# A change to a kernel

A Trainium2 kernel in Tile. Each change is traced through the code before it is run; then its result is given, and at the end why.

## The inputs

From the reference program:

~~~python
kernel_name = 'mk_cond_resid_d2_seqx_r4_52c477'
_drawn_inputs = setup_inputs
def setup_inputs(seed: int=0):
    np.random.seed(seed)
    _w = jnp.asarray
    def _rec_inputs():
        import jax
        import jax.numpy as jnp
        _rk = jax.random.key(seed)
        x = -0.000125 + 0.9999 * jax.random.normal(jax.random.fold_in(_rk, 1), (8, 256, 1024), jnp.float32)
        _lenS = 256 - jax.random.randint(jax.random.fold_in(_rk, 7), (8,), 0, max(1, 256 // 4) + 1, jnp.int32)
        _lenS2 = 256 - jax.random.randint(jax.random.fold_in(_rk, 8), (8,), 0, max(1, 256 // 4) + 1, jnp.int32)
        itok_B_0_7 = jax.random.randint(jax.random.fold_in(_rk, 11), (8,), 0, 8, jnp.int32)
        itok_B_0_15 = jax.random.randint(jax.random.fold_in(_rk, 12), (8,), 0, 16, jnp.int32)
        return (x, itok_B_0_7, itok_B_0_15)
    x, itok_B_0_7, itok_B_0_15 = _rec_inputs()
    def _L0_cond_setup():
        import jax, jax.numpy as jnp
        import numpy as np
        TOP_K = 2
        LANG_BIAS = 5.0
        SCALING = 32.0 / 16.0
        LANGUAGE_PAD_ID = -1
        key = jax.random.key(seed)
        ks = jax.random.split(key, 6)
        B, T, D, O, E, R = (4, 512, 1024, 1024, 8, 16)
        x = jax.random.normal(ks[0], (B, T, D), dtype=jnp.float32)
        language_ids = jax.random.randint(ks[1], (B,), 0, E).astype(jnp.int64)
        W = jax.random.normal(ks[2], (O, D), dtype=jnp.float32) * (1.0 / np.sqrt(D))
        Wr = jax.random.normal(ks[3], (E, D), dtype=jnp.float32) * (1.0 / np.sqrt(D))
        A = jax.random.normal(ks[4], (E, R, D), dtype=jnp.float32) * (1.0 / np.sqrt(D))
        Bm = jax.random.normal(ks[5], (O, R), dtype=jnp.float32) * 0.0
        Bm = jnp.broadcast_to(Bm, (E, O, R)) + jax.random.normal(ks[5], (E, O, R), dtype=jnp.float32) * 0.02
        return {'x': x, 'language_ids': language_ids, 'W': W, 'Wr': Wr, 'A': A, 'B': Bm}
    _L0_cond_all = _L0_cond_setup()
    _L0_cond_in = {k: v for k, v in _L0_cond_all.items() if k in ('W', 'Wr', 'A', 'B')}
    del _L0_cond_all
    def _L1_cond_setup():
        import jax, jax.numpy as jnp
        import numpy as np
        MAX_LORAS = 16
        IN, OUT = (1024, 1024)
        B, S = (8, 512)
        key = jax.random.key(seed)
        k1, k2, k3 = jax.random.split(key, 3)
        x = jax.random.normal(k1, (B, S, IN), dtype=jnp.float32)
        adapter_ids = jax.random.randint(k2, (B,), 0, MAX_LORAS)
        weight = jax.random.normal(k3, (MAX_LORAS, OUT, IN), dtype=jnp.float32) * 0.02
        return {'x': x, 'adapter_ids': adapter_ids, 'weight': weight}
    _L1_cond_all = _L1_cond_setup()
    _L1_cond_in = {k: v for k, v in _L1_cond_all.items() if k in ('weight',)}
    del _L1_cond_all
    return {'x': x, 'itok_B_0_7': itok_B_0_7, 'itok_B_0_15': itok_B_0_15, 'L0_cond_W': _L0_cond_in['W'], 'L0_cond_Wr': _L0_cond_in['Wr'], 'L0_cond_A': _L0_cond_in['A'], 'L0_cond_B': _L0_cond_in['B'], 'L1_cond_weight': _L1_cond_in['weight']}
def setup_inputs(seed=0):
    import zlib
    import numpy as np
    out = dict(_drawn_inputs(seed))
    spreads = {}
    factors = {'L0_cond_Wr': 4.977}
    for name, (base, spread) in spreads.items():
        noise = np.random.default_rng([zlib.crc32(name.encode()), seed]).standard_normal(out[name].shape)
        drawn = base * np.exp(spread * noise) if base else spread * noise
        out[name] = jnp.asarray(drawn.astype(out[name].dtype))
    for name, factor in factors.items():
        out[name] = (out[name] * factor).astype(out[name].dtype)
    return out
~~~

## The kernel

This version passes the check below.

~~~python
from contextlib import ExitStack
import concourse.bass as bass
import concourse.tile as tile
from concourse import mybir
from concourse.bass import ts
from concourse.masks import make_identity
from concourse._compat import with_exitstack
F32 = mybir.dt.float32
I32 = mybir.dt.int32
AF = mybir.ActivationFunctionType
ALU = mybir.AluOpType
AX = mybir.AxisListType
PSUM = bass.MemoryType.PSUM
P = 128
NE = 8
LANG_BIAS = 5.0
SCALING = 2.0
NEG = -3.0e38
WARM = 6
@with_exitstack
def kernel_body(
    ctx: ExitStack,
    tc: tile.TileContext,
    xT: bass.AP,
    lang: bass.AP,
    adapt: bass.AP,
    w11T: bass.AP,
    wT: bass.AP,
    awT: bass.AP,
    bT: bass.AP,
    w1: bass.AP,
    out: bass.AP,
):
    nc = tc.nc
    D = O = 1024
    E = NE
    ER = awT.shape[2] - E
    EA = ER + E
    R = ER // E
    NB = lang.shape[1]
    NAD = w1.shape[0]
    S = 256
    KC = D // P
    KH = KC // 2
    TH = NB * S // 2
    TQ = TH // 2
    OG = O // 2
    OQ = OG // 2
    C = TH // P
    CQ = C // 2
    SH = S // 2
    const = ctx.enter_context(tc.tile_pool(name="const", bufs=1))
    blocks = ctx.enter_context(tc.tile_pool(name="blocks", bufs=1))
    sub1 = ctx.enter_context(tc.tile_pool(name="sub1", bufs=1))
    sub2 = ctx.enter_context(tc.tile_pool(name="sub2", bufs=2))
    sub3 = ctx.enter_context(tc.tile_pool(name="sub3", bufs=1))
    psum = ctx.enter_context(tc.tile_pool(name="psum", bufs=1, space=PSUM))
    IJ = ("11", "12", "21", "22")
    xb = {ij: blocks.tile([P, KH, TH], F32, name=f"x{ij}") for ij in IJ}
    yb = {ij: blocks.tile([P, KH, TH], F32, name=f"y{ij}") for ij in IJ}
    wb = {ij: blocks.tile([P, KH, OG], F32, name=f"w{ij}") for ij in IJ}
    def flat(blk):
        return blk.rearrange("p k n -> p (k n)")
    def pair(name, n):
        return psum.tile([P, 2, TQ], F32, name=name, tag=f"pair{n}")
    def single(name, n):
        return psum.tile([P, TQ], F32, name=name, tag=f"single{n}")
    def halves(pair_):
        return [pair_[:, v, :] for v in range(2)]
    def singles(name):
        return [single(f"{name}{v}", v) for v in range(2)]
    role = [0, 1, 2]
    def roles(name):
        a, x, b = role
        role[:] = [x, b, a]
        return lambda which: pair(f"{which}_{name}", dict(A=a, X=x, B=b)[which])
    def yq(ij):
        return flat(yb[ij]).rearrange("p (q m n) -> p q m n", q=4, m=2)
    def xk(k, j, c):
        return xb[f"{k // KH + 1}{j+1}"][:, k % KH, c * TQ : (c + 1) * TQ]
    aw_sb = flat(yb["12"])[:, : KC * EA].rearrange("p (k e) -> p k e", k=KC)
    hT = [flat(yb["22"])[:, j * C * ER : (j + 1) * C * ER].rearrange("p (c e) -> p c e", c=C) for j in range(2)]
    small = {}
    def rtile(shape, tag):
        if tag not in small:
            n = 1
            for s in shape[1:]:
                n *= s
            at = small.get(None, KC * EA)
            small[None] = at + n
            t = flat(yb["12"])[:, at : at + n]
            small[tag] = t if len(shape) == 2 else t.rearrange("p (c e) -> p c e", c=shape[1])
        return small[tag]
    b_sb = const.tile([ER, O], F32, name="b_sb")
    ids = const.tile([1, 2, NB], I32, name="ids")
    def load_x(queue, i, j, c, k0, k1):
        queue.dma_start(
            xb[f"{i+1}{j+1}"][:, k0:k1, c * TQ : (c + 1) * TQ], xT[i, j, c, k0:k1].rearrange("k p n -> p k n")
        )
    def load_w(i, j):
        nc.sync.dma_start(wb[f"{i+1}{j+1}"], wT[2 * i + j - 1])
    def load_w11(queue, h, k0, k1):
        queue.dma_start(
            wb["11"][:, k0:k1, h * OQ : (h + 1) * OQ], w11T[h, k0:k1].rearrange("k p n -> p k n")
        )
    def load_aw(queue, k0, k1):
        queue.dma_start(aw_sb[:, k0:k1, :], awT[k0:k1].rearrange("k p e -> p k e"))
    load_w11(nc.scalar, 0, 2, 3)
    load_x(nc.sync, 0, 0, 0, 2, 3)
    load_aw(nc.scalar, 2, 4)
    load_x(nc.sync, 0, 0, 0, 3, 4)
    load_w11(nc.scalar, 0, 3, 4)
    load_x(nc.sync, 0, 0, 0, 0, 1)
    load_w11(nc.scalar, 0, 0, 2)
    load_x(nc.sync, 0, 0, 0, 1, 2)
    load_aw(nc.scalar, 0, 2)
    load_w11(nc.sync, 1, 0, 4)
    load_x(nc.sync, 0, 0, 1, 0, 2)
    load_x(nc.sync, 0, 0, 1, 2, 4)
    load_aw(nc.sync, 4, 8)
    load_x(nc.sync, 1, 0, 0, 0, 4)
    load_x(nc.sync, 1, 0, 1, 0, 4)
    load_x(nc.sync, 0, 1, 0, 0, 4)
    load_x(nc.sync, 1, 1, 0, 0, 4)
    load_x(nc.sync, 0, 1, 1, 0, 4)
    load_x(nc.sync, 1, 1, 1, 0, 4)
    load_w(0, 1)
    nc.sync.dma_start(b_sb, bT)
    load_w(1, 1)
    load_w(1, 0)
    ident = const.tile([P, P], F32, name="ident")
    make_identity(nc, ident)
    desc_i = const.tile([P, E], I32, name="desc_i")
    nc.gpsimd.iota(desc_i, pattern=[[-1, E]], base=E, channel_multiplier=0)
    ecol_i = const.tile([P, E], I32, name="ecol_i")
    nc.gpsimd.iota(ecol_i, pattern=[[1, E]], base=0, channel_multiplier=0)
    desc = const.tile([P, E], F32, name="desc")
    nc.vector.tensor_copy(desc, desc_i)
    ecol = const.tile([P, E], F32, name="ecol")
    nc.vector.tensor_copy(ecol, ecol_i)
    nc.gpsimd.dma_start(ids[:, 0, :], lang)
    nc.gpsimd.dma_start(ids[:, 1, :], adapt)
    ids_f = const.tile([1, 2 * NB], F32, name="ids_f")
    bias = const.tile([P, NB, E], F32, name="bias")
    aid_i = const.tile([1, NB], I32, name="aid_i")
    ones = const.tile([1, P], F32, name="ones")
    nc.vector.memset(ones, 1.0)
    def use_ids(wide):
        nc.vector.tensor_tensor(
            bias,
            wide.unsqueeze(2).to_broadcast([P, NB, E]),
            ecol.unsqueeze(1).to_broadcast([P, NB, E]),
            ALU.is_equal,
        )
        nc.vector.tensor_scalar(bias, bias, LANG_BIAS, None, ALU.mult)
    def use_adapter_ids():
        nc.vector.tensor_copy(ids_f, ids.rearrange("o t b -> o (t b)"))
        wrap = const.tile([1, NB], F32, name="wrap")
        nc.vector.tensor_scalar(wrap, ids_f[:, NB:], 0.0, float(NAD), ALU.is_lt, ALU.mult)
        nc.vector.tensor_tensor(wrap, ids_f[:, NB:], wrap, ALU.add)
        nc.vector.tensor_scalar(aid_i, wrap, 0.0, float(NAD - 1), ALU.max, ALU.min)
    def copy(out_, x, scale=1.0):
        if scale == 1.0:
            nc.scalar.copy(out_, x)
        else:
            nc.scalar.activation(out_, x, AF.Copy, scale=scale)
    def tt(out_, x, y, op):
        nc.vector.tensor_tensor(out_, x, y, op)
    def add(out_, x, y):
        tt(out_, x, y, ALU.add)
    def minus(out_, x, y):
        tt(out_, x, y, ALU.subtract)
    def add_identity(blk, k0=0, k1=KH):
        d = bass.AP(blk.tensor, blk.offset + k0 * (OG + P), [blk.ap[0], [OG + P, k1 - k0], [1, P]])
        add(d, d, ident.unsqueeze(1).to_broadcast([P, k1 - k0, P]))
    hg = [const.tile([ER, 2, TQ], F32, name=f"hg{j}") for j in range(2)]
    lg = [rtile([P, C, E], f"lg{j}") for j in range(2)]
    gate8 = {}
    projected = {}
    def project(j, c, banks=None, some=range(KC), first=True, last=True):
        if first:
            projected[j, c] = banks
        ps = projected[j, c]
        for k in some:
            for r in range(CQ):
                v, u = divmod(r, 2)
                nc.tensor.matmul(
                    ps[v][:, u * EA : (u + 1) * EA],
                    lhsT=xk(k, j, c)[:, ts(r, P)],
                    rhs=aw_sb[:, k, :],
                    start=(first and k == some[0] and u == 0),
                    stop=(last and k == some[-1]),
                    skip_group_check=True,
                )
    def take(j, c):
        ps = projected[j, c]
        b0 = (2 * j + c) * (CQ // 2)
        for v in range(2):
            two = slice(c * CQ + 2 * v, c * CQ + 2 * v + 2)
            h = ps[v][:, : 2 * EA].rearrange("p (u e) -> p u e", u=2)
            add(lg[j][:, two, :], h[:, :, ER:], bias[:, b0 + v, :].unsqueeze(1).to_broadcast([P, 2, E]))
            nc.scalar.copy(hT[j][:, two, :], h[:, :, :ER])
    def first_max(src, j, n):
        m = rtile([P, C], f"m{n}")
        place = rtile([P, C, E], f"place{n}")
        first = rtile([P, C], f"first{n}")
        hot = rtile([P, C, E], f"hot{n}")
        wide = [P, C, E]
        return m, hot, [
            lambda: nc.vector.tensor_reduce(m, src, AX.X, ALU.max),
            lambda: tt(place, src, m.unsqueeze(2).to_broadcast(wide), ALU.is_equal),
            lambda: tt(place, place, desc.unsqueeze(1).to_broadcast(wide), ALU.mult),
            lambda: nc.vector.tensor_reduce(first, place, AX.X, ALU.max),
            lambda: tt(hot, place, first.unsqueeze(2).to_broadcast(wide), ALU.is_equal),
        ]
    def gating(j):
        m1, hot1, ops1 = first_max(lg[j], j, 1)
        rest = rtile([P, C, E], "rest")
        m2, hot2, ops2 = first_max(rest, j, 2)
        dm = rtile([P, C], "dm")
        ex = rtile([P, C], "ex")
        den = rtile([P, C], "den")
        g1 = rtile([P, C], "g1")
        g2 = rtile([P, C], "g2")
        wide = [P, C, E]
        def onto_h():
            h = hT[j].rearrange("p c (e r) -> p (c e) r", r=R)
            g = hot1.rearrange("p c e -> p (c e)").unsqueeze(2).to_broadcast([P, C * E, R])
            tt(h, h, g, ALU.mult)
        ops = ops1 + [
            lambda: nc.vector.scalar_tensor_tensor(rest, hot1, NEG, lg[j], ALU.mult, ALU.add)
        ] + ops2 + [
            lambda: minus(dm, m2, m1),
            lambda: nc.scalar.activation(ex, dm, AF.Exp),
            lambda: nc.vector.tensor_scalar(den, ex, 1.0, None, ALU.add),
            lambda: nc.vector.reciprocal(g1, den),
            lambda: nc.vector.tensor_scalar(g1, g1, SCALING, None, ALU.mult),
            lambda: tt(g2, g1, ex, ALU.mult),
            lambda: tt(hot1, hot1, g1.unsqueeze(2).to_broadcast(wide), ALU.mult),
            lambda: tt(hot2, hot2, g2.unsqueeze(2).to_broadcast(wide), ALU.mult),
            lambda: add(hot1, hot1, hot2),
        ]
        return [(0.26, f) for f in ops] + [(us(2 * TQ), onto_h)]
    def turn(j, banks):
        for n in range(C):
            nc.tensor.transpose(banks[n // CQ][:, ts(n % CQ, P)], hT[j][:, n, :], ident)
        for c, ps_g in enumerate(banks):
            copy(hg[j][:, c, :], ps_g, -1.0 if j else 1.0)
    bdiff = const.tile([ER, OG + 3 * OQ], F32, name="bdiff")
    def b_differences():
        minus(bdiff[:, :OG], b_sb[:, :OG], b_sb[:, OG:])
        for n, x in enumerate((b_sb[:, :OG], b_sb[:, OG:], bdiff[:, :OG])):
            minus(bdiff[:, OG + n * OQ : OG + (n + 1) * OQ], x[:, :OQ], x[:, OQ:])
    def b_part(rows):
        x = (b_sb[:, :OG], b_sb[:, OG:], bdiff[:, :OG])[rows]
        return x[:, :OQ], x[:, OQ:], bdiff[:, OG + rows * OQ : OG + (rows + 1) * OQ]
    now = {"pe": 0.0, "dve": 0.0}
    events = {}
    queue = []
    done = {}
    hold = [""]
    def us(n):
        return (n + 66) / 960
    def vec(t, fn, key=None):
        fn()
        now["dve"] += t
        done[key] = now["dve"] + 0.1
    def event(name, later=0.0):
        events[name] = now["pe"] + later
    def free(q):
        return max((events[w] for w in q[1]), default=0.0) if all(w in events for w in q[1]) else None
    def ahead(until):
        while now["dve"] < until:
            may = [
                (t, i)
                for i, t in enumerate(map(free, queue))
                if t is not None and t < until and queue[i][2][0] in (hold[0] or queue[i][2][0])
            ]
            ready = [i for t, i in may if t <= now["dve"]]
            if ready:
                t, _, key, fn = queue.pop(ready[0])
                vec(t, fn, key)
            elif may:
                now["dve"] = min(may)[0]
            else:
                return
    def force(key):
        if key not in done:
            n = [q[2] for q in queue].index(key)
            for q in [q for q in queue[: n + 1] if free(q) is not None]:
                queue.remove(q)
                now["dve"] = max(now["dve"], free(q))
                vec(q[0], q[3], q[2])
        assert key in done, key
        now["pe"] = max(now["pe"], done[key] + 0.1)
    def after(t, fn, key=None):
        ahead(now["pe"])
        now["dve"] = max(now["dve"], now["pe"] + 0.2)
        vec(t, fn, key)
    def block_sums(fn, out_, x, y, n, what=(), name=None):
        w = KH // n
        cut = lambda t, c: t[:, c * w : (c + 1) * w, :]
        size = out_.shape[2] * w
        return [
            (us(size), what, f"{name}{c}", lambda c=c: fn(cut(out_, c), cut(x, c), cut(y, c))) for c in range(n)
        ]
    def w_sum(fn, out_, x, y, what=(), name=None):
        return block_sums(fn, wb[out_], wb[x], wb[y], 2, what, name)
    subs = {}
    NQ = TQ // 2
    spare = lambda at, n: flat(xb["11"])[:, at : at + n]
    def third(key, leaf, lhs, rhs, place, what):
        ra = lambda i, j: lhs()[:, j, ts(i, P)]
        rb = lambda i, j: rhs()[:, i, ts(j, NQ)]
        n0, n1 = slice(0, NQ), slice(NQ, TQ)
        t, own = {}, {}
        at = {"r13": 0, "r2": P, "r4": 2 * P, "q13": 3 * P, "q2": 3 * P + NQ, "q4": 3 * P + 2 * NQ}
        me = f"{key}:L{leaf}"
        def op(name, tag, fn, x, y, what):
            width = P if name[0] == "r" else NQ
            def run():
                if place == 0:
                    t[name] = sub3.tile([P, width], F32, name=f"{name}_{key}{leaf}", tag=tag)
                elif place == 3:
                    t[name] = flat(yb["12"])[:, 2048 + at[tag] : 2048 + at[tag] + width]
                else:
                    t[name] = spare(1536 + (place - 1) * 1152 + at[tag], width)
                fn(t[name], *(t[v] if isinstance(v, str) else v() for v in (x, y)))
            return us(width), what, f"{me}.{name}", run
        A, B = (lambda i, j: lambda: ra(i, j)), (lambda i, j: lambda: rb(i, j))
        ops = [
            op("r1", "r13", add, A(1, 0), A(1, 1), what),
            op("q1", "q13", minus, B(0, 1), B(0, 0), what),
            op("r2", "r2", minus, "r1", A(0, 0), what),
            op("q2", "q2", minus, B(1, 1), "q1", what),
            op("r4", "r4", minus, A(0, 1), "r2", what),
            op("q4", "q4", minus, B(1, 0), "q2", what),
        ]
        ops3 = [
            op("r3", "r13", minus, A(0, 0), A(1, 0), (f"{me}.5",)),
            op("q3", "q13", minus, B(1, 1), B(0, 1), (f"{me}.5",)),
        ]
        def piece(n, acc=None, banks=None, fresh=False):
            if n in (1, 5):
                own[n] = (single(f"P{n}_{key}{leaf}", n // 5) if banks is None else banks[n // 5])[:, n0]
            for x in {3: ("r4",), 4: ("q4",), 5: ("r1", "q1"), 6: ("r2", "q2", "P1"), 7: ("r3", "q3", "P6")}.get(n, ()):
                force(f"{me}.{x}")
            out_, l, r = {
                1: lambda: (own[1], ra(0, 0), rb(0, 0)),
                2: lambda: (acc[:, 0, n0], ra(0, 1), rb(1, 0)),
                3: lambda: (acc[:, 0, n1], t["r4"], rb(1, 1)),
                4: lambda: (acc[:, 1, n0], ra(1, 1), t["q4"]),
                5: lambda: (own[5], t["r1"], t["q1"]),
                6: lambda: (own[1], t["r2"], t["q2"]),
                7: lambda: (own[1], t["r3"], t["q3"]),
            }[n]()
            nc.tensor.matmul(out_, lhsT=l, rhs=r, start=(n in (1, 5) or fresh and n in (2, 4)), stop=True, skip_group_check=True)
            now["pe"] += 0.432
            event(f"{me}.{n}", 0.2)
        def take(n, dest, base=None, sub=False):
            cut = lambda v: {1: v[:, 0, n0], 6: v[:, 0, n1], 5: v[:, :, n1]}[n]
            if n == 7:
                cut = lambda v: v[:, 1, :].rearrange("p (j n) -> p j n", j=2)
            src = own[5 if n == 5 else 1]
            if n in (5, 7):
                src = src.unsqueeze(1).to_broadcast([P, 2, NQ])
            evict(NQ if n in (1, 6) else TQ, cut(dest), src, None if base is None else cut(base), f"{me}.P{n}", sub)
        return ops, ops3, piece, take
    def make_subs(key, w, x, leaves=(), what=(), last=(), place=0, early=False):
        before = (f"{last}:P7",) if last else ()
        leaf2 = what + ((f"{last}:L2.7",) if last else ())
        def a(i, j):
            return wb[w][:, 2 * j : 2 * j + 2, i * OQ : (i + 1) * OQ]
        def b(i, j):
            return xb[x][:, 2 * i : 2 * i + 2, j * TQ : (j + 1) * TQ]
        t = {}
        def op(name, fn, x, y, what):
            pool = sub2 if name[1] == "2" else sub1
            width = OQ if name[0] == "s" else TQ
            def run():
                if place and name[1] == "1":
                    at = 0 if name[0] == "s" else 512
                    t[name] = spare(at, 2 * width).rearrange("p (k n) -> p k n", k=2)
                else:
                    t[name] = pool.tile([P, 2, width], F32, name=f"{name}_{key}", tag=name)
                fn(t[name], *(t[v] if isinstance(v, str) else v for v in (x, y)))
            return us(2 * width), what, f"{key}.{name}", run
        late = [
            (us(2 * OQ), (f"{key}:P6",), f"{key}.s4", lambda: minus(t["s2"], a(0, 1), t["s2"])),
            (us(2 * TQ), (f"{key}:P6",), f"{key}.t4", lambda: minus(t["t2"], b(1, 0), t["t2"])),
        ]
        deep = {}
        if 2 in leaves:
            deep[2] = third(key, 2, lambda: a(0, 1), lambda: b(1, 0), 0, leaf2)
        if 3 in leaves:
            deep[3] = third(key, 3, lambda: t["s2"], lambda: b(1, 1), 1, (f"{key}:P6",))
        if 4 in leaves:
            deep[4] = third(key, 4, lambda: a(1, 1), lambda: t["t2"], 3 if early else 2, (f"{key}:P6",))
        subs[key] = (a, b, t, late, deep)
        return [
            op("s1", add, a(1, 0), a(1, 1), what),
            op("t1", minus, b(0, 1), b(0, 0), what),
            op("s2", minus, "s1", a(0, 0), what),
            op("t2", minus, b(1, 1), "t1", what),
        ] + (deep[2][0] if 2 in leaves else []) + [
            op("s3", minus, a(0, 0), a(1, 0), what + before),
            op("t3", minus, b(1, 1), b(0, 1), what + before),
        ]
    def evict(n, dest, acc, base=None, key=None, sub=False):
        if base is None:
            copy(dest, acc, -1.0 if sub else 1.0)
            done[key] = now["pe"] + us(n) + 0.2
        else:
            after(us(n), lambda: minus(dest, base, acc) if sub else add(dest, acc, base), key)
    def multiply(up=None, tokens=None):
        def mm(acc, lhs, rhs, first=False, rows=None, c=0, part=(0, 1), ms=(0, 1), need=()):
            for key in need:
                force(key)
            steps = [(lhs[:, k, ts(m, P)], rhs[:, k, :], m) for k in part for m in ms] if part else []
            if up is not None and rows is not None:
                steps += [(up[rows][:, ts(m, P)], hg[tokens][:, c, :], m) for m in ms]
            for i, (l, r, m) in enumerate(steps):
                nc.tensor.matmul(
                    acc[:, m, :],
                    lhsT=l,
                    rhs=r,
                    start=(first and i < len(ms)),
                    stop=(i >= len(steps) - len(ms)),
                    skip_group_check=True,
                )
                now["pe"] += 0.859
        return mm
    def opening(key, dest):
        idle = pair("idle", 2)
        for i in range(WARM):
            nc.tensor.matmul(idle[:, 0, :P], lhsT=ident, rhs=ident, start=True, stop=True)
        mm = multiply()
        ops = make_subs(key, "11", "11")
        sums_of = [ops[i][3] for i in range(6)]
        a, b, t, late, _ = subs.pop(key)
        X = pair(f"X_{key}", 0)
        A = pair(f"A_{key}", 1)
        add_identity(wb["11"], 0, 2)
        mm(X, a(0, 1), b(1, 0), True, part=(0,))
        project(0, 0, singles("ps_h_0_0"), (2,), last=False)
        mm(X, a(0, 1), b(1, 0), part=(1,))
        nc.scalar.copy(dest[:, 0], X)
        project(0, 0, None, (3,), False, False)
        mm(A, a(0, 0), b(0, 0), True, part=(0,))
        project(0, 0, None, (0,), False, False)
        mm(A, a(0, 0), b(0, 0), part=(1,))
        project(0, 0, None, (1,), False, False)
        use_adapter_ids()
        add_identity(wb["11"], 2, 4)
        for f in sums_of[:4]:
            f()
        q1, q2, q3 = (dest[:, q] for q in (1, 2, 3))
        ops, ops3, piece, out = third(key, 5, lambda: t["s1"], lambda: t["t1"], 0, ())
        for o in ops[:2]:
            vec(o[0], o[3], o[2])
        add(dest[:, 0], A, dest[:, 0])
        wide = pair("ids_wide", 2)[:, 0, :NB]
        nc.tensor.matmul(wide, lhsT=ones, rhs=ids_f[:, :NB], start=True, stop=True)
        use_ids(wide)
        own = halves(pair(f"P5_{key}", 0))
        B = pair(f"B_{key}", 2)
        def both(n):
            out(n, q3)
            out(n, q1)
        def add_B(q):
            for m, n in ((0, 2 * NQ), (1, NQ)):
                add(q[:, m, :n], B[:, m, :n], q[:, m, :n])
        piece(1, banks=own)
        piece(5, banks=own)
        both(1)
        mm(A, t["s2"], t["t2"])
        event(f"{key}:P6")
        for o in ops[2:]:
            vec(o[0], o[3], o[2])
        for f in sums_of[4:]:
            f()
        for o in ops3:
            vec(o[0], o[3], o[2])
        late[0][3]()
        next_leaf = third(key, 3, lambda: t["s2"], lambda: b(1, 1), 3, ())
        for o in next_leaf[0]:
            vec(o[0], o[3], o[2])
        late[1][3]()
        piece(6)
        both(6)
        for n in (2, 3, 4):
            piece(n, B, fresh=True)
        project(0, 0, None, (KH,), False, False)
        piece(7)
        both(7)
        add(q1, A, q1)
        for q in (q3, q1):
            out(5, q, q)
        add_B(q3)
        project(0, 0, None, range(KH + 1, KC), False)
        take(0, 0)
        ops, ops3, piece, out = next_leaf
        mm(A, t["s3"], t["t3"])
        add(dest[:, 3], A, dest[:, 3])
        quarter = halves(pair("ps_h_0_1", 0))
        chunk = lambda k: project(0, 1, quarter, (k,), k == 0, k == KC - 1)
        chunk(0)
        piece(1)
        out(1, q1, q1)
        piece(5)
        for o in ops3:
            vec(o[0], o[3], o[2])
        chunk(1)
        piece(6)
        out(6, q1, q1)
        next_leaf = third(key, 4, lambda: a(1, 1), lambda: t["t2"], 0, ())
        for o in next_leaf[0]:
            vec(o[0], o[3], o[2])
        chunk(2)
        for n in (2, 3, 4):
            piece(n, B)
        chunk(3)
        piece(7)
        out(7, q1, q1)
        last_out = out
        ops, ops3, piece, out = next_leaf
        last_out(5, q1, q1)
        add_B(q1)
        chunk(4)
        chunk(5)
        piece(1)
        out(1, q2)
        piece(5)
        for o in ops3:
            vec(o[0], o[3], o[2])
        chunk(6)
        piece(6)
        out(6, q2)
        for n in (2, 3, 4):
            piece(n, A)
        chunk(7)
        piece(7)
        out(7, q2)
        add_identity(wb["22"])
        for f in w_sum(minus, "21", "22", "21"):
            f[3]()
        b_differences()
        out(5, q2, q2)
        add(q2, A, q2)
    def product(key, base, dest, lora=None, tokens=None, sub=False, joined=None, between=None):
        a, b, t, late, deep = subs.pop(key)
        mm = multiply(dict(zip("01d", b_part(lora))) if lora is not None else None, tokens)
        new = roles(key)
        old = [base[:, q] if base is not None else None for q in range(4)]
        at = [dest[:, q] for q in range(4)]
        K = lambda *names: [f"{key}.{n}" for n in names]
        def put(q, acc, more=False, name=None):
            evict(2 * TQ, at[q], acc, at[q] if more else old[q], f"{key}.{name}", sub)
        def join(q):
            if joined is not None:
                y, x = joined
                nc.gpsimd.dma_start(y[:, q], x[:, q], accum_op=ALU.add)
                events[f"{key}:join{q}"] = now["dve"] + 8.0
        own = list(deep[2][1]) if 2 in deep else []
        own += late[:1] + (deep[3][0] if 3 in deep else []) + late[1:] + (deep[4][0] if 4 in deep else [])
        own += (deep[3][1] if 3 in deep else []) + (deep[4][1] if 4 in deep else [])
        queue[:0] = own
        A = new("A")
        mm(A, a(0, 0), b(0, 0), True)
        X = new("X")
        nc.scalar.copy(X, A)
        if 2 in deep:
            _, _, piece, take = deep[2]
            piece(1)
            take(1, at[0], old[0], sub)
            B = new("B")
            mm(B, t["s1"], t["t1"], True, "1", 1, ms=(0,), need=K("s1", "t1"))
            piece(5)
            mm(A, t["s2"], t["t2"], need=K("s2", "t2"))
            event(f"{key}:P6", 0.2)
            put(1, A, name="A6")
            piece(6)
            take(6, at[0], old[0], sub)
            mm(B, t["s1"], t["t1"], True, "1", 1, ms=(1,))
            put(3, B, name="B5")
            for n in (2, 3, 4):
                piece(n, X)
            mm(X, None, None, False, "0", 0, part=())
            piece(7)
            take(7, at[0], old[0], sub)
            take(5, at[0], at[0], sub)
            put(0, X, True, "X2")
        else:
            B = new("B")
            mm(B, t["s1"], t["t1"], True, "1", 1, need=K("s1", "t1"))
            put(3, B, name="B5")
            mm(A, t["s2"], t["t2"], need=K("s2", "t2"))
            event(f"{key}:P6", 0.2)
            put(1, A, name="A6")
            mm(X, a(0, 1), b(1, 0), False, "0", 0)
            put(0, X, name="X2")
        join(0)
        mm(A, t["s3"], t["t3"], need=K("s3", "t3", "A6"))
        event(f"{key}:P7", 0.2)
        put(3, A, True, "A7")
        join(3)
        if 4 in deep:
            _, _, piece4, take4 = deep[4]
            piece4(1)
            take4(1, at[2], old[2], sub)
        if between is not None:
            between(X)
        if 3 in deep:
            hold[0] = key
            _, _, piece, take = deep[3]
            force(f"{key}.X2")
            piece(1, banks=halves(X))
            take(1, at[1], at[1], sub)
            force(f"{key}.B5")
            mm(B, None, None, False, "d", 1, part=())
            piece(5, banks=halves(X))
            if 4 in deep:
                piece4(5)
            piece(6)
            take(6, at[1], at[1], sub)
            if 4 in deep:
                piece4(6)
                take4(6, at[2], old[2], sub)
            for n in (2, 3, 4):
                piece(n, B)
            piece(7)
            take(7, at[1], at[1], sub)
            take(5, at[1], at[1], sub)
            if 4 in deep:
                force(f"{key}.A7")
                mm(A, None, None, False, "1", 0, part=())
        elif 4 in deep:
            mm(B, t["s2"], b(1, 1), False, "d", 1, ms=(0,), need=K("s4", "B5"))
            piece4(5)
            mm(B, t["s2"], b(1, 1), False, "d", 1, ms=(1,))
            piece4(6)
            take4(6, at[2], old[2], sub)
        else:
            mm(B, t["s2"], b(1, 1), False, "d", 1, need=K("s4", "B5"))
        put(1, B, True, "B3")
        join(1)
        if 4 in deep:
            if 3 not in deep:
                force(f"{key}.A7")
                mm(A, None, None, False, "1", 0, part=())
            for n in (2, 3, 4):
                piece4(n, A)
            piece4(7)
            take4(7, at[2], old[2], sub)
            take4(5, at[2], at[2], sub)
            put(2, A, True, "A4")
        else:
            mm(A, a(1, 1), t["t2"], False, "1", 0, need=K("t4", "A7"))
            put(2, A, name="A4")
        join(2)
        hold[0] = ""
        ahead(now["pe"])
    todo = []
    def pump(place, last=7):
        share = sum(t[0] for t in todo) / (last - place + 1)
        i = 0
        while i < len(todo) and (share > 0.3 or place == last):
            if todo[i][1] > place:
                i += 1
                continue
            t, _, fn = todo.pop(i)
            fn()
            share -= t
    def pieces(fn, out_, x, y, n):
        return [(t, 0, f) for t, _, _, f in block_sums(fn, out_, x, y, n)]
    half_of = lambda ij, i: flat(xb[ij])[:, i * KH * OG : (i + 1) * KH * OG].rearrange(
        "p (k n) -> p k n", k=KH
    )
    rawset = [
        {"12": half_of("12", 0), "22": half_of("12", 1), "11": wb["12"], "21": wb["11"], "t": wb["21"]},
        {"12": half_of("21", 0), "11": half_of("21", 1), "22": half_of("22", 0), "21": half_of("22", 1), "t": wb["22"]},
    ]
    s_last = []
    syset = [
        [lambda i=i: spare(i * 512, 512) for i in range(3)] + [lambda: s_last[0]],
        [lambda i=i: spare(1536 + i * 512, 512) for i in range(4)],
    ]
    sums, adapter = {}, {}
    order = [b for b in range(NB // 2, NB)] + [b for b in range(NB // 2)]
    def load_w1(u, *which):
        if u >= NB:
            return
        if u not in adapter:
            b = order[u]
            adapter[u] = nc.sync.value_load(aid_i[0:1, b : b + 1], min_val=0, max_val=NAD - 1)
        for ij in which:
            i, g = int(ij[0]) - 1, int(ij[1]) - 1
            nc.sync.dma_start(
                rawset[u % 2][ij], w1[bass.ds(adapter[u], 1), g, i].rearrange("a p k n -> p (a k) n")
            )
    def prep_w1(u, first):
        v = rawset[u % 2]
        return (
            [(0.69, first, lambda: add_identity(v["11"])), (0.69, first, lambda: add_identity(v["22"]))]
            + [(t[0], first, t[2]) for t in pieces(minus, v["12"], v["12"], v["11"], 2)]
            + [(t[0], first, t[2]) for t in pieces(minus, v["t"], v["22"], v["12"], 2)]
        )
    def yhalf(b):
        j, r = divmod(b, NB // 2)
        c, s = divmod(r, 2)
        def half(i, k):
            v = yq(f"{k+1}{j+1}").rearrange("p (r c) m n -> p r c m n", c=2)[:, :, c]
            return v[:, :, :, s * S + i * SH : s * S + (i + 1) * SH]
        return half
    def prep_y(u):
        half = yhalf(order[u])
        if not s_last:
            s_last.append(sub1.tile([P, 512], F32, name="s_last", tag="s3"))
        sums[u] = [t().rearrange("p (r m n) -> p r m n", r=2, m=2) for t in syset[u % 2]]
        s1, s2, s3, s4 = sums[u]
        return [
            (0.69, 0, lambda: add(s1, half(1, 0), half(1, 1))),
            (0.69, 0, lambda: minus(s2, s1, half(0, 0))),
            (0.69, 0, lambda: minus(s3, half(0, 0), half(1, 0))),
            (0.69, 0, lambda: minus(s4, half(0, 1), s2)),
        ]
    def adapt(u):
        b = order[u]
        half = yhalf(b)
        s1, s2, s3, s4 = sums[u]
        w = rawset[u % 2]
        accs = {}
        new = roles(f"1_{u}")
        def mm(name, lhs, rhs, first=False):
            if first:
                accs[name] = new(name)[:, 0, :]
            for k in range(KH):
                nc.tensor.matmul(
                    accs[name],
                    lhsT=lhs[:, k // 2, k % 2, :],
                    rhs=rhs[:, k, :],
                    start=(first and k == 0),
                    stop=(k == KH - 1),
                    skip_group_check=True,
                )
            return accs[name]
        def store(i, o0=0, o1=O, queue=nc.sync):
            r = b * S + i * SH
            queue.dma_start(out[r : r + SH, o0:o1], z[i][:, o0:o1])
        z = [
            pool.tile([P, O], F32, name=f"z_{u}_{i}", tag=tag)
            for i, (pool, tag) in enumerate(((sub1, "t1"), (sub1, "t3")) if u % 2 else ((sub2, "t2"), (sub2, "t2")))
        ]
        c11, c12, c21, c22 = (z[i][:, ts(j, OG)] for i in range(2) for j in range(2))
        if u + 1 == NB:
            adapt_last(half, sums[u], w, z, mm, store)
            return
        neg = b >= NB // 2
        join = minus if neg else add
        def onto(dest, acc):
            join(dest, dest, acc)
        def first(dest, acc):
            copy(dest, acc, -1.0 if neg else 1.0)
        first(c11, mm("A", half(0, 0), w["11"], True))
        for t in pieces(minus, w["11"], w["t"], w["11"], 2):
            t[2]()
        pump(1)
        first(c22, mm("B", s1, w["12"], True))
        load_w1(u + 2, "12")
        pump(2)
        first(c12, mm("A", s2, w["t"]))
        for t in pieces(minus, w["t"], w["21"], w["t"], 2):
            t[2]()
        pump(3)
        onto(c11, mm("X", half(0, 1), w["21"], True))
        load_w1(u + 2, "21")
        pump(4)
        onto(c22, mm("A", s3, w["11"]))
        load_w1(u + 2, "11")
        pump(5)
        onto(c12, mm("B", s4, w["22"]))
        store(0)
        load_w1(u + 2, "22")
        pump(6)
        first(c21, mm("A", half(1, 1), w["t"]))
        store(1)
        pump(7)
    def adapt_last(half, sy, w, z, mm, store):
        s1, s2, s3, s4 = sy
        m = OG // 2
        accs = [t[:, :m] for t in singles("A_last")]
        c11, c12, c21, c22 = (z[i][:, ts(j, OG)] for i in range(2) for j in range(2))
        def in_two(lhs, rhs, first=False):
            for v, acc in enumerate(accs):
                for k in range(KH):
                    nc.tensor.matmul(
                        acc,
                        lhsT=lhs[:, k // 2, k % 2, :],
                        rhs=rhs[:, k, ts(v, m)],
                        start=(first and k == 0),
                        stop=(k == KH - 1),
                        skip_group_check=True,
                    )
                yield ts(v, m), acc
        for o, acc in in_two(half(0, 0), w["11"], True):
            copy(c11[:, o], acc)
        for t in pieces(minus, w["11"], w["t"], w["11"], 2):
            t[2]()
        copy(c22, mm("B", s1, w["12"], True))
        for o, acc in in_two(s2, w["t"]):
            copy(c12[:, o], acc)
        for t in pieces(minus, w["t"], w["21"], w["t"], 2):
            t[2]()
        add(c11, mm("X", half(0, 1), w["21"], True), c11)
        for o, acc in in_two(s3, w["11"]):
            add(c22[:, o], acc, c22[:, o])
        store(1, OG, O)
        add(c12, mm("B", s4, w["22"]), c12)
        store(0)
        ends = in_two(half(1, 1), w["t"])
        o, acc = next(ends)
        nc.vector.tensor_copy(c21[:, o], acc)
        store(1, 0, m)
        o, acc = next(ends)
        nc.scalar.copy(c21[:, o], acc)
        store(1, m, OG, nc.scalar)
    ctx.enter_context(tc.manual_schedule())
    y11, y12, y21, y22 = (yq(ij) for ij in IJ)
    def run(ops):
        for o in ops:
            vec(o[0], o[3], o[2])
    def add_x(out_, x, k0=0, k1=KH):
        nc.gpsimd.dma_start(xb[out_][:, k0:k1], xb[x][:, k0:k1], accum_op=ALU.add)
    def add_raw(out_, i, j):
        for c in range(2):
            nc.gpsimd.dma_start(
                xb[out_][:, :, c * TQ : (c + 1) * TQ], xT[i, j, c].rearrange("k p n -> p k n"), accum_op=ALU.add
            )
    def raw(out_, i, j):
        for c in range(2):
            nc.sync.dma_start(xb[out_][:, :, c * TQ : (c + 1) * TQ], xT[i, j, c].rearrange("k p n -> p k n"))
    opening("1", y21)
    done.clear()
    now["pe"], now["dve"] = 0.0, 6.0
    after(0.4, lambda: take(0, 1))
    for i, (t, f) in enumerate(gating(0)):
        vec(t, f, "gates0")
    project(1, 0, halves(pair("ps_h_1_0", 2)))
    now["pe"] += 7.5
    subs2 = make_subs("2", "12", "21", (2, 4), early=True)
    run(subs2[:2])
    after(0.4, lambda: take(1, 0))
    run(subs2[2:])
    project(1, 1, singles("ps_h_1_1"))
    now["pe"] += 7.5
    force("gates0")
    turn(0, halves(pair("ps_g_0", 2)))
    after(0.4, lambda: take(1, 1))
    now["pe"] += 1.8
    for k in (0, 2):
        add_x("12", "11", k, k + 2)
    event("T1", 17.0)
    for k in (0, 2):
        add_x("22", "12", k, k + 2)
    event("T2", 30.0)
    queue += [(t, (), f"gate{i}", f) for i, (t, f) in enumerate(gating(1))]
    gates = queue[-1][2]
    queue += make_subs("5", "21", "12", (2, 3, 4), ("T1",), "2", 1)
    def turn_1(X):
        force(gates)
        turn(1, halves(X))
        now["pe"] += 1.8
    product("2", y21, y11, 0, 0, between=turn_1)
    raw("21", 0, 1)
    add_raw("21", 1, 1)
    event("T3", 30.0)
    queue += w_sum(add, "11", "21", "11", (), "S2")
    queue += make_subs("6", "11", "22", (2, 4), ("T2",), "5", 0)
    queue += w_sum(minus, "12", "11", "12", (), "S4")
    product("5", None, y22, 1, 1)
    raw("12", 1, 1)
    event("x22", 14.0)
    queue += make_subs("3", "12", "12", (2, 4), ("x22",), "6", 1)
    product("6", y21, y21, sub=True)
    add_raw("22", 1, 0)
    event("T4", 20.0)
    queue += w_sum(minus, "21", "11", "22", (), "S3")
    queue += make_subs("7", "21", "21", (2,), ("T3",), "3", 0)
    product("3", y22, y12, 2, 1, joined=(y12, y21))
    load_w1(0, "21", "12", "22", "11")
    event("w0", 18.0)
    queue += make_subs("4", "22", "22", (2, 3, 4), ("T4",), "7", 1)
    product("7", y21, y21, joined=(y22, y21))
    queue += [(t, ("w0",), f"4.w{i}", f) for i, (t, _, f) in enumerate(prep_w1(0, 0))]
    y0 = []
    def prep_y0(i):
        y0[:] = y0 or prep_y(0)
        y0[i][2]()
    queue += [(0.6, ("4:P7", "7:join2"), f"4.y{i}", lambda i=i: prep_y0(i)) for i in range(4)]
    product("4", y21, y21, 1, 0)
    for q in list(queue):
        q[3]()
    load_w1(1, "22", "12", "11", "21")
    role[1:] = role[2], role[1]
    for u in range(NB):
        if u + 1 < NB:
            todo += prep_y(u + 1)
            todo += prep_w1(u + 1, 4)
        adapt(u)
def kernel(
    x,
    itok_B_0_7,
    itok_B_0_15,
    L0_cond_W,
    L0_cond_Wr,
    L0_cond_A,
    L0_cond_B,
    L1_cond_weight,
):
    import numpy as np
    import concourse.bacc as bacc
    from concourse.bass_utils import run_bass_kernel_spmd
    x, W, Wr, A, Bm, W1 = (
        np.asarray(v) for v in (x, L0_cond_W, L0_cond_Wr, L0_cond_A, L0_cond_B, L1_cond_weight)
    )
    NB, S, D = x.shape
    O = W.shape[0]
    E, R, _ = A.shape
    def k_major(m):
        return m.T.reshape(D // P, P, m.shape[0])
    arrays = {
        "xT": x.reshape(2, 2, 512, 2, 4, P).transpose(3, 0, 1, 4, 5, 2),
        "lang": np.asarray(itok_B_0_7).reshape(1, NB),
        "adapt": np.asarray(itok_B_0_15).reshape(1, NB),
        "w11T": W[:512, :512].reshape(2, 256, 4, P).transpose(0, 2, 3, 1),
        "wT": W.reshape(2, 512, 2, 4, P).transpose(0, 2, 4, 3, 1).reshape(4, P, 4, 512)[1:],
        "awT": np.concatenate([k_major(A.reshape(E * R, D)), k_major(Wr)], 2),
        "bT": Bm.transpose(0, 2, 1).reshape(E * R, O),
        "w1": W1.reshape(-1, 2, O // 2, 2, 4, P).transpose(0, 1, 3, 5, 4, 2),
    }
    arrays = {f"{n}_dram": np.ascontiguousarray(a) for n, a in arrays.items()}
    nc = bacc.Bacc("TRN2", target_bir_lowering=False, num_devices=1)
    args = [
        nc.dram_tensor(n, a.shape, mybir.dt.from_np(a.dtype), kind="ExternalInput").ap()
        for n, a in arrays.items()
    ]
    args.append(nc.dram_tensor("out_dram", (NB * S, O), F32, kind="ExternalOutput").ap())
    with tile.TileContext(nc) as tc:
        kernel_body(tc, *args)
    r = run_bass_kernel_spmd(nc, [arrays], core_ids=[0])
    return r.results[0]["out_dram"].reshape(NB, S, O)
~~~

## The check

Each version is built for the chip and then run in the instruction-level simulator with its race detector on. The run must end, and the outputs must be finite and agree with the reference within bounds. A version can fail by a data race, a semaphore race, a deadlock, NaN or inf, wrong values, a read of memory that it has not written, or a refusal by the build. The simulator fills memory that was never written with NaN and refuses most reads of bytes that still belong to an earlier tile. Tile gives a tile its slot at its first write; tiles of one tag take their slots in the order in which the code first writes them, while other ready work may be reordered; a deadlock over slots is found when the kernel is built. The race detector takes semaphore waits and drains, with what follows from them, as order. Queue order serves between TensorE's matmuls and transposes, except in the row-tile case below; on another engine it does not order a compute instruction's write after an earlier compute instruction's read, whatever the distance. It also counts as data races, when nothing orders them, two engines on one PSUM bank and 32-partition quadrant, reads included; two matmuls from different row tiles of one tiling mode into one bank and quadrant; and two Pool instructions in which different Q7 cores both read or both write the same 16 partitions, the cores being counted from each operand's start partition. A wait on an engine's compute instruction covers its earlier compute instructions. Most reads of SBUF or PSUM bytes last written under another tensor's name are refused, padding included.

## Change 1, to the kernel above

~~~diff
--- before.py
+++ after.py
@@ -80,6 +80,8 @@
         return xb[f"{k // KH + 1}{j+1}"][:, k % KH, c * TQ : (c + 1) * TQ]
     aw_sb = flat(yb["12"])[:, : KC * EA].rearrange("p (k e) -> p k e", k=KC)
     hT = [flat(yb["22"])[:, j * C * ER : (j + 1) * C * ER].rearrange("p (c e) -> p c e", c=C) for j in range(2)]
+    QS = P // 4
+    squares = [flat(yb["22"])[:, (2 + j) * C * ER : (3 + j) * C * ER] for j in range(2)]
     small = {}
     def rtile(shape, tag):
         if tag not in small:
@@ -173,7 +175,7 @@
     def add_identity(blk, k0=0, k1=KH):
         d = bass.AP(blk.tensor, blk.offset + k0 * (OG + P), [blk.ap[0], [OG + P, k1 - k0], [1, P]])
         add(d, d, ident.unsqueeze(1).to_broadcast([P, k1 - k0, P]))
-    hg = [const.tile([ER, 2, TQ], F32, name=f"hg{j}") for j in range(2)]
+    hg = [const.tile([ER, 4, C, QS], F32, name=f"hg{j}") for j in range(2)]
     lg = [rtile([P, C, E], f"lg{j}") for j in range(2)]
     gate8 = {}
     projected = {}
@@ -234,18 +236,23 @@
             lambda: nc.scalar.activation(ex, dm, AF.Exp),
             lambda: nc.vector.tensor_scalar(den, ex, 1.0, None, ALU.add),
             lambda: nc.vector.reciprocal(g1, den),
-            lambda: nc.vector.tensor_scalar(g1, g1, SCALING, None, ALU.mult),
+            lambda: nc.vector.tensor_scalar(g1, g1, -SCALING if j else SCALING, None, ALU.mult),
             lambda: tt(g2, g1, ex, ALU.mult),
             lambda: tt(hot1, hot1, g1.unsqueeze(2).to_broadcast(wide), ALU.mult),
             lambda: tt(hot2, hot2, g2.unsqueeze(2).to_broadcast(wide), ALU.mult),
             lambda: add(hot1, hot1, hot2),
         ]
-        return [(0.26, f) for f in ops] + [(us(2 * TQ), onto_h)]
-    def turn(j, banks):
-        for n in range(C):
-            nc.tensor.transpose(banks[n // CQ][:, ts(n % CQ, P)], hT[j][:, n, :], ident)
-        for c, ps_g in enumerate(banks):
-            copy(hg[j][:, c, :], ps_g, -1.0 if j else 1.0)
+        return [(0.26, f) for f in ops] + [(us(2 * TQ), onto_h), (us(2 * TQ), lambda: turn(j))]
+    def turn(j):
+        nc.vector.transpose(squares[j], hT[j].rearrange("p n (b r) -> p b n r", b=4))
+        v = squares[j].rearrange("p (b n) -> p b n", b=4)
+        for a in range(4):
+            for b in range(4):
+                nc.sync.dma_start(
+                    hg[j][b * QS : (b + 1) * QS, a].rearrange("p n q -> p (n q)"), v[a * QS : (a + 1) * QS, b]
+                )
+    def turned(j, c):
+        return hg[j][:, :, c * CQ : (c + 1) * CQ, :].rearrange("p a n q -> p n a q")
     bdiff = const.tile([ER, OG + 3 * OQ], F32, name="bdiff")
     def b_differences():
         minus(bdiff[:, :OG], b_sb[:, :OG], b_sb[:, OG:])
@@ -418,7 +425,7 @@
                 force(key)
             steps = [(lhs[:, k, ts(m, P)], rhs[:, k, :], m) for k in part for m in ms] if part else []
             if up is not None and rows is not None:
-                steps += [(up[rows][:, ts(m, P)], hg[tokens][:, c, :], m) for m in ms]
+                steps += [(up[rows][:, ts(m, P)], turned(tokens, c), m) for m in ms]
             for i, (l, r, m) in enumerate(steps):
                 nc.tensor.matmul(
                     acc[:, m, :],
@@ -547,7 +554,7 @@
         b_differences()
         out(5, q2, q2)
         add(q2, A, q2)
-    def product(key, base, dest, lora=None, tokens=None, sub=False, joined=None, between=None):
+    def product(key, base, dest, lora=None, tokens=None, sub=False, joined=None):
         a, b, t, late, deep = subs.pop(key)
         mm = multiply(dict(zip("01d", b_part(lora))) if lora is not None else None, tokens)
         new = roles(key)
@@ -608,8 +615,6 @@
             _, _, piece4, take4 = deep[4]
             piece4(1)
             take4(1, at[2], old[2], sub)
-        if between is not None:
-            between(X)
         if 3 in deep:
             hold[0] = key
             _, _, piece, take = deep[3]
@@ -854,9 +859,7 @@
     project(1, 1, singles("ps_h_1_1"))
     now["pe"] += 7.5
     force("gates0")
-    turn(0, halves(pair("ps_g_0", 2)))
     after(0.4, lambda: take(1, 1))
-    now["pe"] += 1.8
     for k in (0, 2):
         add_x("12", "11", k, k + 2)
     event("T1", 17.0)
@@ -864,13 +867,8 @@
         add_x("22", "12", k, k + 2)
     event("T2", 30.0)
     queue += [(t, (), f"gate{i}", f) for i, (t, f) in enumerate(gating(1))]
-    gates = queue[-1][2]
     queue += make_subs("5", "21", "12", (2, 3, 4), ("T1",), "2", 1)
-    def turn_1(X):
-        force(gates)
-        turn(1, halves(X))
-        now["pe"] += 1.8
-    product("2", y21, y11, 0, 0, between=turn_1)
+    product("2", y21, y11, 0, 0)
     raw("21", 0, 1)
     add_raw("21", 1, 1)
     event("T3", 30.0)
~~~

### Trace

1. The hunks in order.
   - New `QS = 32`, and `squares[j]` in `yb["22"]` at columns (2+j)·1024.
   - `hg[j]` becomes [128, 4, 8, 32] instead of [128, 2, 512].
   - `gating(j)`: the g1 scale is `-SCALING` for j=1, and `turn(j)` is appended after `onto_h`.
   - `turn` becomes one VectorE transpose plus 16 SBUF-to-SBUF DMAs on sync. The PE transposes, the PSUM banks and the signed copy go. `turned(j, c)` is a view of `hg`.
   - `multiply` uses `turned(tokens, c)` as the moving operand.
   - `product` loses `between`.
   - The top level loses `turn(0, ...)` with pair tag 2, its `now["pe"] += 1.8`, `turn_1` and `force(gates)`.

2. Space and bounds. TH=1024, C=8, ER=128, so C·ER=1024. `yb["22"]` holds 4·1024=4096 columns: `hT[0]` 0–1023, `hT[1]` 1024–2047, `squares[0]` 2048–3071, `squares[1]` 3072–4095. This fills the block exactly. `hg` holds 1024 floats per partition before and after, so there is no growth.

3. Does anything else live in `yb["22"]` meanwhile? `opening` writes `y21`, and product "2" writes `y11`. The gating scratch and `aw_sb` lie in `yb["12"]`: 1088 for the weights, then 128+144+64+144+40, ending at 1608. The `place == 3` leaf begins at 2048 of that block. The first other writer of `yb["22"]` is product "5" through `y22`, and it belongs to the same tensor name.

4. Is the transposed layout right? The input is `hT[j]` as "p b n r", free sizes 4, 8, 32 with steps 32, 128, 1; the output is 1024 contiguous columns. The Trainium skill's VectorE page says this transpose works on independent 32×32 blocks. Block m=b·8+n in partition group a gives `squares[a·32+r, b·256+n·32+q] = hT[a·32+q, n, b·32+r]`.
   - First DMA, a=0, b=0: `v[0:32, 0]`, [32, 256], goes to `hg[0:32, 0]`, [32, 8·32].
   - Middle, a=1, b=2: `v[32:64, 2]` goes to `hg[64:96, 1]`.
   - Last, a=3, b=3: `v[96:128, 3]` goes to `hg[96:128, 3]`.
   Hence `hg[b·32+r, a, n, q]` is rank column b·32+r of token n·128+a·32+q. The 16 DMAs cover all four partition groups and all four a planes, so no byte of `hg` stays unwritten.

5. Does `turned` restore token order? It slices n to c·4…c·4+3 and permutes to "p n a q". Flattened, the column is n·128+a·32+q, 512 in all. For c=1 the first column is token 512, and the last is 7·128+96+31=1023. The contraction index is the partition, b·32+r, matching the rows of `b_sb`. The values agree with the old `hg[j][:, c, :]`.

6. Is the sign kept? Before, j=1 copied with -1.0. Now g1 is multiplied by -2.0, g2=g1·ex is also negative, `hot1` and `hot2` take those signs, and `onto_h` gives -h. For j=0 the scale stays +2.0. The max selection is finished before g1, so nothing there sees the sign.

7. Are the operands legal? The transpose is SBUF to SBUF, with both dims multiples of 32 and three free dims in. The matmul's moving operand has free sizes 4, 4, 32 with steps 32, 256, 1, three free dims, 512 columns, one PSUM bank out. Both take their partitions from dim 0. The operand ranks differ from the outputs' ranks (3 free dims against 1) with equal element counts. Whether the builder insists on equal ranks is not printed, so this remains a risk and not a finding. Each DMA moves between 32-partition slices with matching [32, 256] shapes and a contiguous last dim, without a cast or the X-bar, so the transpose-stream warning does not apply.

8. Is `hg[0]` written before product "2"? `for i, (t, f) in enumerate(gating(0))` runs every closure at once, `turn(0)` last, after both `take(0, 0)` and `take(0, 1)`. Product "2" comes later in program order, so Tile orders its matmuls after all 16 DMAs.

9. With `force(gates)` gone, can product "5" read `hg[1]` before `turn(1)` is emitted? The gate entries have `what=()`, so `free` gives 0.0, and they are queued before the "5" subs. `ahead` takes `ready[0]`, the earliest ready entry; gates are always ready, so no "5" entry passes them. The one filter is `hold[0]`, set only where leaf 3 exists; product "2" has leaves 2 and 4, so it stays empty there. In product "5" the first low-rank read is `mm(B, t["s1"], t["t1"], True, "1", 1, ms=(0,), need=K("s1", "t1"))`. Its `force("5.s1")` emits every free entry in front, all gates included. If "5.s1" is already done, the gates were popped earlier. The suspicion closes on `force`'s loop over `queue[: n + 1]`.

10. Can product "5" overwrite `hT[1]` or `squares[1]` first? Before that force it emits only `take(1, at[0], ...)`, which writes inside quarter 0, columns 0–1023. That is `hT[0]`, already consumed by `turn(0)`. Quarters 1 and 3 are written by `put(1, ...)` and `put(3, ...)`, after the gates. The write-after-read against the DMA sources is tracked by Tile.

11. PSUM and waits removed. Pair tag 2 now goes from `ps_h_1_0`, read by `take(1, 0)`, to product "2"'s B. X in product "2" has no leaf 3, so nothing relied on `turn_1` overwriting it. Dropping 1.8 from `now["pe"]` only moves emission points; the event names still gate each queued entry, and `force` covers the rest.

12. Could the sync queue close a cycle? The 16 DMAs wait on the VectorE transpose. Later sync work (`raw`, `load_w1`) follows them or precedes them in one program order. Each wait points to an earlier instruction, so no cycle forms. VectorE `onto_h` to transpose is a same-engine read-after-write, for which Tile emits a semaphore.

13. Weighing. The layout, sign, coverage and emission order close. The riskiest new access is product "5"'s read of `hg[1]`, closed by `force("5.s1")` draining the gates queued ahead. What remains is builder acceptance of the mixed-rank transpose and matmul operands. The forecast is a pass.

Verdict before the run: it passes the check (chance of passing: 80 in 100).

### Result

The version deadlocked.

~~~text
DeadlockException: Deadlock detected!
Tile r3_52_651 (needed by I-652, InstTensorTensor from kernel.py::170) is waiting for a slot of tag 'r13' of pool 'sub3' (bufs=1); all of that tag's slots are held by r1_52_641.
If the tiles on a line above must be live at the same time, raise bufs= for their tag or give some of them another tag.
  line 946, in kernel: with tile.TileContext(nc) as tc:
~~~

## Trying a fix

`r3_52_651` is `r3` of product "5", leaf 2; it waits for the only `r13` slot, held by `r1_52_641`. `r1` is read by piece 5 and by `r2`, but `ops3` waits for `.5` alone. Product "5" has no base, so its evictions are copies and never call `ahead`. `piece(5)` forces `r1` and `q1`; `piece(6)` then forces `r2`, and `force` first emits `r3`, which `queue[:0] = own` put in front. `r1` cannot be released before `r2`, which stands behind `r3`. Dropping `force(gates)` and the 1.8 additions and lengthening the gates likely left `r2` unemitted by then. `r3` must follow `r2`, and `q3` must follow `q2` likewise. Mending `third` also covers leaves at fixed places, where the same order would overwrite `r1`.

~~~diff
--- before.py
+++ after.py
@@ -334,4 +334,5 @@
                     t[name] = spare(1536 + (place - 1) * 1152 + at[tag], width)
                 fn(t[name], *(t[v] if isinstance(v, str) else v() for v in (x, y)))
+                events[f"{me}.{name}"] = now["dve"]
             return us(width), what, f"{me}.{name}", run
         A, B = (lambda i, j: lambda: ra(i, j)), (lambda i, j: lambda: rb(i, j))
@@ -345,6 +346,6 @@
         ]
         ops3 = [
-            op("r3", "r13", minus, A(0, 0), A(1, 0), (f"{me}.5",)),
-            op("q3", "q13", minus, B(1, 1), B(0, 1), (f"{me}.5",)),
+            op("r3", "r13", minus, A(0, 0), A(1, 0), (f"{me}.5", f"{me}.r2")),
+            op("q3", "q13", minus, B(1, 1), B(0, 1), (f"{me}.5", f"{me}.q2")),
         ]
         def piece(n, acc=None, banks=None, fresh=False):
~~~

`force` computes `free` before its loop, so `r3` stays queued while `r2` is emitted, and `q3` while `q2` is. `piece(6)` forces both readers before `piece(7)` asks for `r3` and `q3`, so its assertion holds. No tile, slot or matmul is added. The remaining risk is what the build refusal hid: the values of the VectorE transpose with its three free dims, and the sixteen DMAs. The order now closes, so a pass is likelier than not. Chance of passing: 77 in 100.

The patched version passed the check.

The run confirms that the order now closes and that the transposed layout gives right values in the check; it was not run on a chip. The patch cures the fault and gives up no part of the change: `r3` before `r2` was never a usable order. The `q` gate and the fixed-place leaves were not tested alone. One claim is too wide: "its evictions are copies and never call `ahead`" holds only up to `take(5, at[0], at[0], sub)`, which has a base and so reaches `after`; that lies behind `piece(6)`, so the account of the deadlock stands.

## Why change 1 failed

The message shows that under `tc.manual_schedule()` `r2` was not moved ahead of the waiting `r3`. Where the written order stands in this way, a tile in a one-slot tag may be written only after every reader of its predecessor on the same engine has been written. In the passing kernel the gate on `r3` was just as weak; only the modelled clock protected it, since `ahead` evidently emitted `r2` early enough. The added `turn` entry of `us(2 * TQ)`, about 1.14, and the dropped advances took that margin away.

On a chip. The build stops while the instructions are being ordered, so no program exists and nothing reaches a chip.

The trace in hindsight. Step 11 went wrong: "Dropping 1.8 from `now["pe"]` only moves emission points; the event names still gate each queued entry, and `force` covers the rest." It assumed that any emission order is safe. The printed `ops3` lines show otherwise: the gate on `r3` names piece 5 but not the other reader of `r1`, and a sweep by `force` does not supply it.

Step 9 quoted `force`'s loop but followed it only for the gates. Its reason why no "5" entry passes them overlooks `queue[:0] = own`; the conclusion about `hg[1]` still holds, since those entries are not free at that first low-rank read. Step 12 looked for a cycle on the sync queue alone, and no step checked slot order for the one-buffer tags of `sub1` and `sub3`; step 11 looked only at PSUM pair tags. Step 13 therefore said wrongly that the emission order closes, and ranked builder acceptance of the mixed-rank operands as the risk that remained; the patched version built with them. The layout, sign and space counts in steps 2, 4, 5 and 6 recount correctly.

To carry over. When a change adds or removes time or forced work in a generator that orders instructions by a modelled clock under `tc.manual_schedule()`, check each pair of tiles sharing a `bufs=1` tag: in every order that the queue can give, a sweep by `force` included, all readers of the earlier tile on the engine that writes the later one must be written before the later tile's first write. A gate on every reader ensures this whatever the clock says.
